# A change to a kernel

A Trainium2 kernel in raw Bass. Each change is traced through the code before it is run; then its result is given, and at the end why.

## The inputs

From the reference program:

~~~python
kernel_name = 'mk_adj_ffn_d4_adj_r2_8b2232'
~~~

The reference program's inputs, by name, type and shape:

~~~text
x: float32 [64, 128, 128]
adj: float32 [64, 128, 128]
L0_gnn_W_rel: float32 [128, 128]
L0_gnn_b_rel: float32 [128]
L0_gnn_W_root: float32 [128, 128]
L0_gnn_ln_gamma: float32 [128]
L0_gnn_ln_beta: float32 [128]
L0_ffn_U_i: float32 [128, 128]
L0_ffn_V_i: float32 [128, 128]
L0_ffn_b_i: float32 [128]
L0_ffn_U_f: float32 [128, 128]
L0_ffn_V_f: float32 [128, 128]
L0_ffn_b_f: float32 [128]
L0_ffn_U_c: float32 [128, 128]
L0_ffn_V_c: float32 [128, 128]
L0_ffn_b_c: float32 [128]
L0_ffn_U_o: float32 [128, 128]
L0_ffn_V_o: float32 [128, 128]
L0_ffn_b_o: float32 [128]
L1_gnn_weight: float32 [256, 128]
L1_gnn_bias: float32 [128]
L1_ffn_Wr: float32 [128, 8]
L1_ffn_br: float32 [8]
L1_ffn_W1: float32 [8, 128, 256]
L1_ffn_b1: float32 [8, 256]
L1_ffn_W2: float32 [8, 256, 128]
L1_ffn_b2: float32 [8, 128]
L1_ffn_gamma: float32 [128]
L1_ffn_beta: float32 [128]
L2_gnn_Wq: float32 [128, 128]
L2_gnn_Wk: float32 [128, 128]
L2_gnn_Wv: float32 [128, 128]
L2_gnn_Wo: float32 [128, 128]
L2_gnn_bo: float32 [128]
L2_ffn_Wr: float32 [128, 8]
L2_ffn_W1s: float32 [128, 512]
L2_ffn_b1s: float32 [512]
L2_ffn_W2s: float32 [512, 128]
L2_ffn_b2s: float32 [128]
L2_ffn_W1p: float32 [8, 128, 512]
L2_ffn_b1p: float32 [8, 512]
L2_ffn_W2p: float32 [8, 512, 128]
L2_ffn_b2p: float32 [8, 128]
L3_gnn_weight: float32 [128, 128]
L3_gnn_bias: float32 [128]
L3_ffn_router_w: float32 [32, 128]
L3_ffn_router_b: float32 [32]
L3_ffn_W1: float32 [32, 128, 32]
L3_ffn_b1: float32 [32, 32]
L3_ffn_W2: float32 [32, 32, 128]
L3_ffn_b2: float32 [32, 128]
~~~

## The kernel

This version passes the check below. Parts that the changes do not touch are left out, as marked.

~~~python
import concourse.bass as bass
from concourse import mybir
from contextlib import ExitStack
FP32 = mybir.dt.float32
INT32 = mybir.dt.int32
UINT32 = mybir.dt.uint32
ALU = mybir.AluOpType
ACT = mybir.ActivationFunctionType
AX = mybir.AxisListType
P = 128
B, T, H = 64, 128, 128
G = 4
NG = B // G
GW = G * T
# ... lines 15 to 21 left out
HP = 32
HC = P // HP
NC = HEADS // HC
E2, F2 = 8, 512
# ... lines 26 to 32 left out
def pipelined(eng, n, parts):
    depth = max(lag for lag, _ in parts)
    first = depth + 2 + depth % 2
# ... lines 36 to 47 left out
def in_turn(n, parts):
    depth = max(lag for lag, _ in parts)
    for j in range(n + depth):
        for lag, emit in parts:
            if 0 <= j - lag < n:
                emit(j - lag)
def unrolled(n, parts):
    in_turn(n, [(lag, lambda i, emit=emit: emit(i, i % 2, i // 2)) for lag, emit in parts])
def reused(eng, sem, i, lag, per=1):
    if isinstance(i, int) and i < lag:
        return
    eng.wait_ge(sem, (i - (lag - 1)) * per)
def program(nc, a, out):
    ctx = ExitStack()
    with ctx:
# ... lines 63 to 68 left out
        def lb(name, shape, dt=FP32):
            return layers[0].enter_context(nc.sbuf_tensor(name, shape, dt))
# ... lines 71 to 76 left out
        def sems(phase, names):
            release()
            held.extend(nc.alloc_semaphore(name=f"{phase}_{n}") for n in names.split())
            return type("Signals", (), dict(zip(names.split(), held)))
        X = sb("X", [P, B * H])
        AT = sb("AT", [P, B * T])
        FEAT = sb("FEAT", [P, B * T])
        AUX = sb("AUX", [P, B * T + B])
        EXP = sb("EXP", [P, 6144])
        BANKS = ctx.enter_context(nc.psum_tensor("BANKS", [P, 8, 512], FP32))
        PS = [BANKS[:, k, :] for k in range(8)]
        ident = sb("ident", [P, P])
# ... lines 89 to 94 left out
        MV = sb("MV", [P, 2, G, 2])
        RS = sb("RS", [P, 2, 5, G])
# ... lines 97 to 107 left out
        POS = sb("POS", [P, 2, B], INT32)
        def cols(t, i, w=GW, at=0, n=None):
            n = w if n is None else n
            return t[:, i * w + at:i * w + at + n] if isinstance(i, int) else t[:, bass.ds(i * w + at, n)]
        def tile(t, k):
            return t[:, k * T:(k + 1) * T]
# ... lines 114 to 138 left out
        def normalise(v, i, par, dst, mv, rs, row, s_done):
            for k in range(G):
                last = v.tensor_scalar(tile(dst[:, par], k), cols(X, i, GW, k * H, H), mv[:, par, k, 0:1],
                                       rs[:, par, row, k:k + 1], ALU.subtract, ALU.mult)
            last.then_inc(s_done, 1)
        def transpose4(pe, ps, src, s_done):
            for k in range(G):
                last = pe.transpose(tile(ps, k), tile(src, k), ident[:])
            last.then_inc(s_done, 1)
# ... lines 148 to 175 left out
        with nc.Block() as block:
            @block.sync
            def _(sp):
                def load(i, par, half):
# ... lines 180 to 208 left out
            def _(pool):
                def dev(i, par, half):
# ... lines 211 to 221 left out
                def dev2(i, par, half):
# ... lines 223 to 379 left out
        with nc.Block() as block:
            @block.sync
            def _(sp):
# ... lines 383 to 385 left out
                def load(i, par, half):
# ... lines 387 to 391 left out
            def _(pool):
# ... lines 393 to 396 left out
                def dev(i, par, half):
                    inverse_deviation(pool, i, par, MV, RS, s.mv, s.var, s.rstd)
                def dev2(i, par, half):
# ... lines 400 to 402 left out
            def _(v):
                def rows(i, par, half):
# ... lines 405 to 504 left out
        R = lb("R", [B, 18, E1])
# ... lines 506 to 522 left out
        with nc.Block() as block:
# ... lines 524 to 562 left out
            def _(v):
# ... lines 564 to 616 left out
                v.tensor_scalar(ONEH1[:], PS[3][0:E1, 2 * B:4 * B], PIDX1[0:E1, 0:1], None, ALU.is_equal).then_inc(s.oneh, 1)
# ... lines 618 to 623 left out
        s = sems("ex1", "w0 w1 w2 w3 h_ps gelu y_ps fb bet m1 z raw mv var rstd n x1")
# ... lines 625 to 630 left out
        with nc.Block() as block:
            @block.sync
            def _(sp):
                def load(i):
# ... lines 635 to 641 left out
            def _(pool):
# ... lines 643 to 646 left out
                def beta(i):
                    if i % G == 0:
                        x = cols(X, i // G).rearrange("p (b h) -> p b h", b=G)
                        pool.tensor_tensor(x, x, bet[:].unsqueeze(1).to_broadcast([P, G, H]), ALU.add).then_inc(s.bet, 1)
                def dev(i):
                    par = i % 2
                    pool.wait_ge(s.mv, i + 1)
                    pool.tensor_tensor(RSB[:, par, 0, 0:1], MVB[:, par, 0, 1:2], epsilon[:, 0:1], ALU.add).then_inc(s.var, 1)
                    pool.wait_ge(s.var, i + 1)
                    pool.tensor_tensor(RSB[:, par, 1, 0:1], RSB[:, par, 0, 0:1], mhalf[:, 0:1], ALU.pow).then_inc(s.rstd, 1)
# ... lines 657 to 659 left out
            def _(pe):
                def up(i):
# ... lines 662 to 667 left out
                    last.then_inc(s.h_ps, 1)
                def down(i):
# ... lines 670 to 673 left out
                    pe.wait_ge(s.gelu, i + 1)
# ... lines 675 to 679 left out
                    last.then_inc(s.y_ps, 1)
# ... lines 681 to 683 left out
            def _(act):
                def gelu(i):
                    act.wait_ge(s.h_ps, i + 1)
# ... lines 687 to 691 left out
                    last.then_inc(s.gelu, 1)
                def first(i):
                    act.wait_ge(s.y_ps, i + 1)
                    reused(act, s.z, i, 2)
                    act.activation(M1[:, i % 2, 0:H], tile(PS[2 + i % 2], 0), ACT.Copy, scale=WBC[:, 2 * i:2 * i + 1]).then_inc(s.m1, 1)
                in_turn(B, [(0, gelu), (1, first)])
            @block.vector
            def _(v):
# ... lines 700 to 704 left out
                def stats(i):
                    v.wait_ge(s.z, i + 1)
                    v.bn_stats(STATSB[:, i % 2, 0, :], Z1[:, i % 4, :]).then_inc(s.raw, 1)
                def aggr(i):
                    wait_apart(v, s.raw, i + 1)
                    v.bn_aggr(MVB[:, i % 2, 0, :], STATSB[:, i % 2, 0, :]).then_inc(s.mv, 1)
# ... lines 711 to 713 left out
                def residual(i):
                    v.wait_ge(s.rstd, i + 1)
# ... lines 716 to 722 left out
        s = sems("l2a", "w zero raw mv var rstd xn x_ps xT keep v_ps v x1 scaled")
# ... lines 724 to 729 left out
        with nc.Block() as block:
# ... lines 731 to 744 left out
            def _(pool):
# ... lines 746 to 748 left out
                def dev(i, par, half):
                    inverse_deviation(pool, i, par, MV, RS, s.mv, s.var, s.rstd)
                def keep(i, par, half):
                    pool.wait_ge(s.xT, i + 1)
                    pool.tensor_copy(cols(FEAT, i), WB[:, par]).then_inc(s.keep, 1)
                    pool.wait_ge(s.xn, i + 1)
                    x = cols(X, i).rearrange("p (b h) -> p b h", b=G)
                    pool.tensor_tensor(x, x, bo_b[:].unsqueeze(1).to_broadcast([P, G, H]), ALU.add).then_inc(s.x1, 1)
# ... lines 757 to 759 left out
            def _(v):
                def stats(i, par, half):
                    statistics(v, i, par, STATS, MV, s.raw, s.mv)
                def norm(i, par, half):
                    v.wait_ge(s.rstd, i + 1)
# ... lines 765 to 767 left out
                v.tensor_scalar(WqP[:], WqP[:], float(HD) ** -0.5, None, ALU.mult).then_inc(s.scaled, 1)
                pipelined(v, NG, [(1, norm), (0, stats)])
            @block.tensor
            def _(pe):
                def xT(i, par, half):
                    pe.wait_ge(s.xn, i + 1)
# ... lines 774 to 784 left out
            def _(act):
                def xT(i, par, half):
                    act.wait_ge(s.x_ps, i + 1)
                    reused(act, s.keep, i, 2)
                    reused(act, s.v_ps, i, 2)
                    act.copy(WB[:, par], PS[0]).then_inc(s.xT, 1)
                def values(i, par, half):
                    act.wait_ge(s.v_ps, i + 1)
                    act.copy(cols(VAL, i), PS[1]).then_inc(s.v, 1)
                pipelined(act, NG, [(2, values), (1, xT)])
        s = sems("att", "zero qk_ps qk score top ex pT pTa vp pv inv ot y x1")
# ... lines 796 to 802 left out
        with nc.Block() as block:
# ... lines 804 to 813 left out
            def _(pe):
# ... lines 815 to 821 left out
                def scores(i, par, half):
                    pe.wait_ge(s.qk, i + 1)
                    reused(pe, s.ex, i, 1, 2)
                    for j in range(HC):
                        rows = slice(HP * j, HP * (j + 1))
# ... lines 827 to 831 left out
                def transpose(i, par, half):
                    for k in range(2):
                        if not isinstance(i, int) or i >= 1:
                            pe.wait_ge(s.pTa, 2 * i)
                            if not isinstance(i, int) or i >= 2:
                                pe.wait_ge(s.x1, i - 1)
                        pe.wait_ge(s.ex, 2 * i + k + 1)
                        for n in range(4):
                            last = pe.transpose(tile(PS[4 + k], n), tile(EXS[:, par], 4 * k + n), ident[:])
                        last.then_inc(s.pT, 1)
                def product(i, par, half):
                    pe.wait_ge(s.vp, i + 1)
                    reused(pe, s.ot, i, 1)
                    for k in range(NC):
                        pe.wait_ge(s.pTa, 2 * i + k + 1)
                        for what in range(2):
                            for n in range(HC):
# ... lines 849 to 851 left out
                                last = pe.matmul(PS[7][HP * n:HP * (n + 1), at:at + T], lhsT,
                                                 tile(PTA[:, par], 4 * k + n), start=True, stop=True)
                    last.then_inc(s.pv, 1)
                def output(i, par, half):
# ... lines 856 to 859 left out
                    for k in range(NC):
                        last = pe.matmul(PS[4][:, 0:H], OT[:, par, k * T:(k + 1) * T], WoP[:, k, :],
# ... lines 862 to 865 left out
            def _(act):
                def qk(i, par, half):
                    act.wait_ge(s.qk_ps, i + 1)
                    reused(act, s.score, i, 2, 2)
                    act.copy(QKS[:, par], PS[6]).then_inc(s.qk, 1)
                def exps(i, par, half):
                    reused(act, s.pT, i, 2, 2)
                    for k in range(2):
                        act.wait_ge(s.top, 2 * i + k + 1)
# ... lines 875 to 878 left out
                        last.then_inc(s.ex, 1)
                pipelined(act, B, [(1, exps), (0, qk)])
            @block.vector
            def _(v):
                def tops(i, par, half):
                    reused(v, s.ex, i, 2, 2)
                    for k in range(2):
                        v.wait_ge(s.score, 2 * i + k + 1)
                        v.tensor_reduce(NEGMAX[:, par, 4 * k:4 * k + 4].rearrange("p (j c) -> p j c", j=2),
                                        BANKS[:, 2 * k:2 * k + 2, 0:NC * T].rearrange("p j (c t) -> p j c t", c=NC),
                                        AX.X, ALU.max, negate=True).then_inc(s.top, 1)
                def weigh(i, par, half):
                    reused(v, s.pv, i, 2)
                    for k in range(2):
                        v.wait_ge(s.pT, 2 * i + k + 1)
                        adj = cols(AT, i, T).unsqueeze(1).to_broadcast([P, 4, T])
                        v.scalar_tensor_tensor(PTA[:, par, 4 * k * T:4 * (k + 1) * T].rearrange("p (n t) -> p n t", n=4),
                                               adj, ADJ_EPS, PS[4 + k].rearrange("p (n t) -> p n t", n=4),
                                               ALU.add, ALU.mult).then_inc(s.pTa, 1)
                def divide(i, par, half):
                    v.wait_ge(s.pv, i + 1)
                    v.reciprocal(INV[:, par, 0:NC * T], PS[7][:, NC * T:2 * NC * T]).then_inc(s.inv, 1)
                    v.wait_ge(s.inv, i + 1)
                    reused(v, s.y, i, 2)
                    v.tensor_tensor(OT[:, par, 0:NC * T], PS[7][:, 0:NC * T], INV[:, par, 0:NC * T], ALU.mult).then_inc(s.ot, 1)
                def add(i, par, half):
                    v.wait_ge(s.y, i + 1)
# ... lines 906 to 913 stand in the diff
        IDX = lb("IDX", [P, 2, G, 8], UINT32)
        IDXG = lb("IDXG", [P, 2, G, 2])
        TH = lb("TH", [P, 2, 2, G])
        OH = lb("OH", [P, NG, G, 2, E2])
        PFA = lb("PFA", [P, NG, G, 2])
        MR = lb("MR", [P, 4, G, E2])
        MS = lb("MS", [P, E2])
        CAR = lb("CAR", [P, 4, E2])
        RB = lb("RB", [P, G, E2])
        PP = lb("PP", [P, G, 2, E2])
        EBASE = lb("EBASE", [P, G, E2])
        UPPER = lb("UPPER", [P, P])
        b1_2 = lb("b1_2", [P, C2])
# ... lines 927 to 942 stand in the diff
            @block.sync
            def _(sp):
                sp.dma_start(wr2[:], a["L2_ffn_Wr"]).then_inc(s.w, 16)
# ... lines 946 to 985 stand in the diff
                    for k in range(G):
                        last = pe.matmul(PS[1][:, k * E2:(k + 1) * E2], tile(WB[:, i % 2], k), wr2[:], start=True, stop=True)
                    last.then_inc(s.lg_ps, 1)
                def up(i):
                    if i == 0:
                        pe.wait_ge(load_sh, 3 * 16)
                    for c in range(C2):
                        u = i * C2 + c
                        reused(pe, s.gelu, u, 2)
                        pe.matmul(PS[2 + c % 2], W1_sh[:, c * P:(c + 1) * P], WB[:, i % 2], start=True, stop=True
                                  ).then_inc(s.h_ps, 1)
                def down(i):
                    pe.wait_ge(s.gelu, (i + 1) * C2)
                    reused(pe, s.add, i, 2)
                    for k in range(G):
                        for c in range(C2):
                            last = pe.matmul(tile(PS[4 + i % 2], k), HSH[:, i % 2, c * GW + k * T:c * GW + (k + 1) * T],
                                             W2_sh[:, c, :], start=(c == 0), stop=(c == C2 - 1))
                    last.then_inc(s.y, 1)
                def rank(i):
                    pe.wait_ge(s.m, i + 1)
                    if i:
                        pe.wait_ge(s.car, i)
                        pe.wait_ge(s.rb, i)
                    dst = PS[6][:, 0:G * E2]
                    pe.matmul(dst, UPPER[:], MR[:, i % 4].rearrange("p g e -> p (g e)"), start=True, stop=False, skip_group_check=True)
                    for k in range(G - 1):
                        rest = MR[:, i % 4, k, :].unsqueeze(1).to_broadcast([P, G - 1 - k, E2])
                        pe.matmul(PS[6][:, (k + 1) * E2:G * E2].rearrange("p (g e) -> p g e", e=E2), ones[:], rest,
                                  start=False, stop=False, skip_group_check=True)
                    before = CAR[:, i % 4, :].unsqueeze(1).to_broadcast([P, G, E2])
# ... lines 1017 to 1023 stand in the diff
                def xT(i):
                    act.wait_ge(s.x_ps, i + 1)
# ... lines 1026 to 1031 stand in the diff
                    reused(act, s.y, i, 2)
                    for c in range(C2):
                        act.wait_ge(s.h_ps, i * C2 + c + 1)
                        act.activation(HSH[:, i % 2, c * GW:(c + 1) * GW], PS[2 + c % 2], ACT.Gelu,
                                       bias=b1_2[:, c:c + 1]).then_inc(s.gelu, 1)
# ... lines 1037 to 1051 stand in the diff
                    v.tensor_copy(LG[:, par].rearrange("p g e -> p (g e)"), PS[1][:, 0:G * E2]).then_inc(s.lg, 1)
                    wait_apart(v, s.lg, i + 1)
                    for k in range(G):
                        last = v.max(TOP[:, par, k, :], LG[:, par, k, :])
                    last.then_inc(s.top, 1)
                    wait_apart(v, s.top, i + 1)
                    reused(v, s.th, i, 2)
                    v.tensor_tensor(TH[:, par, 0, :], TOP[:, par, :, 1], TOP[:, par, :, 0], ALU.subtract).then_inc(s.d, 1)
                    for k in range(G):
                        last = v.max_index(IDX[:, par, k, :], TOP[:, par, k, :], LG[:, par, k, :])
                    last.then_inc(s.idx, 1)
                def choice(i):
                    par, ring = i % 2, i % 4
                    v.wait_ge(s.idx, i + 1)
                    v.tensor_copy(IDXG[:, par], IDX[:, par, :, 0:2]).then_inc(s.idf, 1)
                    v.wait_ge(s.th, i + 1)
                    v.tensor_scalar(GATES[:, 0, G * i:G * i + G], TH[:, par, 1, :], -0.5, 0.5, ALU.mult, ALU.add)
                    v.tensor_scalar(GATES[:, 1, G * i:G * i + G], TH[:, par, 1, :], 0.5, 0.5, ALU.mult, ALU.add).then_inc(s.w2, 1)
                    v.wait_ge(s.idf, i + 1)
                    v.tensor_tensor(OH[:, i], iota8[:].unsqueeze(1).unsqueeze(1).to_broadcast([P, G, 2, E2]),
                                    IDXG[:, par].unsqueeze(3).to_broadcast([P, G, 2, E2]), ALU.is_equal).then_inc(s.oh, 1)
                    v.wait_ge(s.oh, i + 1)
                    reused(v, s.rk, i, 3)
                    v.tensor_tensor(MR[:, ring], OH[:, i, :, 0, :], OH[:, i, :, 1, :], ALU.add).then_inc(s.m, 1)
                    v.wait_ge(s.m, i + 1)
                    v.reduce_sum(MS[:], MR[:, ring].rearrange("p g e -> p e g"), AX.X).then_inc(s.ms, 1)
                    v.wait_ge(s.ms, i + 1)
                    v.tensor_tensor(CAR[:, (i + 1) % 4, :], CAR[:, ring, :], MS[:], ALU.add).then_inc(s.car, 1)
                def place(i):
                    v.wait_ge(s.rk, i + 1)
                    v.tensor_tensor(RB[:].rearrange("p g e -> p (g e)"), PS[6][:, 0:G * E2],
                                    EBASE[:].rearrange("p g e -> p (g e)"), ALU.add).then_inc(s.rb, 1)
                    v.wait_ge(s.rb, i + 1)
                    v.tensor_tensor(PP[:], OH[:, i], RB[:].unsqueeze(2).to_broadcast([P, G, 2, E2]), ALU.mult).then_inc(s.pp, 1)
                    v.wait_ge(s.pp, i + 1)
                    v.reduce_sum(PFA[:, i], PP[:], AX.X).then_inc(s.pf, 1)
                    v.wait_ge(s.pf, i + 1)
                    v.tensor_copy(POS[:, :, G * i:G * i + G].rearrange("p n g -> p g n"), PFA[:, i]).then_inc(s.pos, 1)
# ... lines 1090 to 1113 stand in the diff
        AI = lb("AI", [P, E2], INT32)
        BI = lb("BI", [P, E2], INT32)
        NTF = lb("NTF", [P, E2])
        TRI = lb("TRI", [P, E2, E2])
        CUP = lb("CUP", [P, E2, E2])
        CUM = lb("CUM", [P, E2])
        PIDX = lb("PIDX", [P, 1])
        EOF = lb("EOF", [P, NT2])
        EOFI = lb("EOFI", [P, NT2], INT32)
        ROWI = lb("ROWI", [P, NT2], INT32)
        with nc.Block() as block:
            @block.gpsimd
            def _(pool):
                pool.iota(TT, [[1, NT2]], base=0, channel_multiplier=0, allow_small_or_imprecise_dtypes=True)
                pool.iota(PIDX[:], [[0, 1]], base=0, channel_multiplier=1, allow_small_or_imprecise_dtypes=True)
                pool.memset(TRI[:], 1.0).then_inc(s.b0, 1)
# ... lines 1130 to 1160 stand in the diff
                pe.wait_ge(s.oneh, 1)
                for c in range(C2):
                    last = pe.matmul(PS[6 + c // 2][:, (c % 2) * 256:(c % 2) * 256 + NT2], B1P[:, c * P:(c + 1) * P], ONEH[0:E2, :],
                                     start=True, stop=True)
                last.then_inc(s.bb, 1)
# ... lines 1166 to 1178 stand in the diff
                    e = pe.value_load(EOFI[0:1, t:t + 1], min_val=0, max_val=E2 - 1)
                    pe.wait_ge(s.gelu, t + 1)
                    reused(pe, s.y, t, 2)
                    for c in range(C2):
                        last = pe.matmul(PS[4 + t % 2][:, 0:H], tile(HR[:, t % R_H], c),
# ... lines 1184 to 1190 stand in the diff
            def _(act):
                def gelu(t):
                    act.wait_ge(s.h_ps, t + 1)
                    reused(act, s.y_ps, t, R_H)
                    for c in range(C2):
                        last = act.activation(tile(HR[:, t % R_H], c), tile(PS[2 + t % 2], c), ACT.Gelu,
                                              bias=BT[:, c, t:t + 1])
                    last.then_inc(s.gelu, 1)
                act.wait_ge(s.bt, 1)
                in_turn(NT2, [(1, gelu)])
            @block.vector
            def _(v):
                v.wait_ge(s.tot, 1)
                v.tensor_tensor(ZROW[:], PS[7][:, 0:E2], EBASE[:, 0, :], ALU.add).then_inc(s.zr, 1)
                v.tensor_scalar(AI[:], PS[7][:, 0:E2], float(P - 1), None, ALU.add).then_inc(s.ai, 1)
                v.wait_ge(s.ai, 1)
                v.tensor_scalar(BI[:], AI[:], 7, None, ALU.arith_shift_right).then_inc(s.bi, 1)
                v.wait_ge(s.bi, 1)
                v.tensor_copy(NTF[:], BI[:]).then_inc(s.nt, 1)
                v.wait_ge(s.nt, 1)
                v.wait_ge(s.tri, 1)
                v.tensor_tensor(CUP[:], TRI[:], NTF[:].unsqueeze(1).to_broadcast([P, E2, E2]), ALU.mult).then_inc(s.cu, 1)
                v.wait_ge(s.cu, 1)
                v.reduce_sum(CUM[:], CUP[:], AX.X).then_inc(s.cu, 1)
                v.wait_ge(s.cu, 2)
                v.tensor_tensor(GE, TT.unsqueeze(2).to_broadcast([P, NT2, E2]), CUM[:].unsqueeze(1).to_broadcast([P, NT2, E2]),
                                ALU.is_ge).then_inc(s.ge, 1)
                v.wait_ge(s.ge, 1)
                v.reduce_sum(TOE, GE, AX.X).then_inc(s.sel, 1)
                v.tensor_tensor(PRP, GE, NTF[:].unsqueeze(1).to_broadcast([P, NT2, E2]), ALU.mult).then_inc(s.prp, 1)
                v.wait_ge(s.prp, 1)
                v.reduce_sum(PREV, PRP, AX.X).then_inc(s.prv, 1)
                v.wait_ge(s.sel, 1)
                v.tensor_scalar(EOF[:], TOE, float(E2 - 1), None, ALU.min).then_inc(s.ex, 1)
                v.wait_ge(s.prv, 1)
                v.tensor_tensor(DD, TT, PREV, ALU.subtract).then_inc(s.dd, 1)
                v.wait_ge(s.ex, 1)
                v.tensor_scalar(ONEH, EOF[:], PIDX[:, 0:1], None, ALU.is_equal).then_inc(s.oneh, 1)
                v.tensor_copy(EOFI[:], EOF[:]).then_inc(s.ex, 1)
                v.wait_ge(s.dd, 1)
                v.tensor_scalar(DD, DD, float(P), None, ALU.mult).then_inc(s.dd, 1)
                v.wait_ge(s.dd, 2)
                v.scalar_tensor_tensor(ROWF, TOE, float(CAP2), DD, ALU.mult, ALU.add).then_inc(s.row, 1)
# ... lines 1234 to 1240 stand in the diff
                v.tensor_copy(BT[:, 2:4, :], PS[7].rearrange("p (c t) -> p c t", c=2)[:, :, 0:NT2]).then_inc(s.bt, 1)
                def xT(t):
                    v.wait_ge(s.t_ps, t + 1)
                    reused(v, s.h_ps, t, 3)
                    v.tensor_copy(XTI[:, t % 3, :], PS[t % 2][:, 0:P]).then_inc(s.xT, 1)
                def result(t):
                    e = v.value_load(EOFI[0:1, t:t + 1], min_val=0, max_val=E2 - 1)
                    v.wait_ge(s.y_ps, t + 1)
                    if t >= R_OUT:
# ... lines 1250 to 1270 stand in the diff
        s_got = (s.got0, s.got1, s.got2)
        GOT = EXP[:, 0:3 * 2 * GW].rearrange("p (a n k) -> p a n k", a=3, n=2)
        dw = lb("dw", [H, H])
        dwn = lb("dwn", [H, H])
        w3 = lb("w3", [H, H])
        b3g = lb("b3g", [H, 1])
        rw3 = lb("rw3", [H, E3])
        rb3 = lb("rb3", [P, E3])
# ... lines 1279 to 1284 left out
        HOT_T = AUX[0:E3, 0:B * T]
        b2_3 = lb("b2_3", [E3, H])
        NONE = -1e30
        with nc.Block() as block:
            @block.sync
            def _(sp):
                sp.dma_start(w3[:], a["L3_gnn_weight"]).then_inc(s.w, 16)
                sp.dma_start(b3g[:], column(a["L3_gnn_bias"])).then_inc(s.w, 16)
# ... lines 1293 to 1310 stand in the diff
                    inverse_deviation(pool, i, par, MVB, RSB, s.mv2, s.var2, s.rstd2)
# ... lines 1312 to 1318 stand in the diff
                    pe.wait_ge(s.xn, i + 1)
                    reused(pe, s.xT, i, 1)
                    transpose4(pe, PS[0], WA[:, par], s.x_ps)
                def support(i, par, half):
                    pe.wait_ge(s.xT, i + 1)
                    reused(pe, s.sw, i, 1)
                    for k in range(G):
                        last = pe.matmul(tile(PS[1], k), tile(WB[:, par], k), dw[:], start=True, stop=True)
                    last.then_inc(s.sw_ps, 1)
                def conv(i, par, half):
                    pe.wait_ge(s.sw, i + 1)
                    reused(pe, s.relu, i, 1)
                    for k in range(G):
                        last = pe.matmul(tile(PS[2], k), tile(WC2[:, par], k), cols(AT, i, GW, k * T, T),
# ... lines 1333 to 1342 left out
                def logits(i, par, half):
                    pe.wait_ge(s.f, i + 1)
                    reused(pe, s.lg, i, 1)
                    for k in range(G):
                        last = pe.matmul(PS[5][:, k * E3:(k + 1) * E3], tile(WF[:, par], k), rw3[:], start=True, stop=True)
                    last.then_inc(s.lg_ps, 1)
                def hot(i, par, half):
                    pe.wait_ge(s.hot, i + 1)
                    reused(pe, s.hot_T, i, 1)
                    for k in range(G):
                        last = pe.transpose(PS[6][0:E3, k * T:(k + 1) * T], HOT[:, par, k, :], ident[:])
# ... lines 1354 to 1356 left out
                pipelined(pe, NG, [(2, conv), (1, xT), (4, logits), (1, support), (2, back), (3, feat), (5, hot)])
            @block.scalar
            def _(act):
                def xT(i, par, half):
                    act.wait_ge(s.x_ps, i + 1)
                    reused(act, s.sw_ps, i, 2)
                    act.copy(WB[:, par], PS[0]).then_inc(s.xT, 1)
                def support(i, par, half):
                    act.wait_ge(s.sw_ps, i + 1)
                    reused(act, s.conv, i, 2)
                    act.copy(WC2[:, par], PS[1]).then_inc(s.sw, 1)
# ... lines 1368 to 1371 left out
                def feat(i, par, half):
                    act.wait_ge(s.f_ps, i + 1)
                    reused(act, s.keep, i, 2)
                    reused(act, s.lg_ps, i, 2)
                    act.copy(WF[:, par], PS[4]).then_inc(s.f, 1)
                def hot(i, par, half):
                    act.wait_ge(s.hT_ps, i + 1)
                    act.copy(cols(HOT_T, i), PS[6][0:E3, :]).then_inc(s.hot_T, 1)
                act.wait_ge(s.w, 5 * 16)
                pipelined(act, NG, [(2, relu), (1, xT), (1, support), (3, feat), (5, hot)])
# ... lines 1382 to 1388 stand in the diff
                            x = cols(X, b, H)
                            last = v.scalar_tensor_tensor(x, GOT[:, i % 3, n, k * H:(k + 1) * H], GATES[:, n, b:b + 1], x,
                                                          ALU.mult, ALU.add)
                        last.then_inc((s.half, s.used)[n], 1)
                        v.wait_ge((s.half, s.used)[n], i + 1)
                def stats(i, par, half):
                    statistics(v, i, par, STATS, MV, s.raw, s.mv)
                def norm(i, par, half):
                    v.wait_ge(s.rstd, i + 1)
                    reused(v, s.x_ps, i, 2)
                    normalise(v, i, par, WA, MV, RS, 1, s.xn)
                def add(i, par, half):
                    v.wait_ge(s.back, i + 1)
                    v.tensor_tensor(cols(X, i), cols(X, i), PS[3], ALU.add).then_inc(s.x1, 1)
                    wait_apart(v, s.x1, i + 1)
                    statistics(v, i, par, STATSB, MVB, s.raw2, s.mv2)
                def norm2(i, par, half):
                    v.wait_ge(s.rstd2, i + 1)
                    reused(v, s.f_ps, i, 2)
                    normalise(v, i, par, WE, MVB, RSB, 1, s.xn2)
                def top(i, par, half):
                    v.wait_ge(s.lg_ps, i + 1)
                    v.tensor_tensor(LG3[:, par], PS[5][:, 0:G * E3].rearrange("p (g e) -> p g e", g=G),
                                    rb3[:].unsqueeze(1).to_broadcast([P, G, E3]), ALU.add).then_inc(s.lg, 1)
                    wait_apart(v, s.lg, i + 1)
                    for k in range(G):
                        last = v.max(TOP3[:, par, k, :], LG3[:, par, k, :])
                    last.then_inc(s.top, 1)
                    wait_apart(v, s.top, i + 1)
                    for k in range(G):
                        last = v.max_index(IDX3[:, par, k, :], TOP3[:, par, k, :], LG3[:, par, k, :])
                    last.then_inc(s.idx, 1)
                    v.wait_ge(s.idx, i + 1)
                    v.tensor_copy(IDXG3[:, par], IDX3[:, par]).then_inc(s.idf, 1)
                    v.wait_ge(s.idf, i + 1)
# ... lines 1424 to 1428 left out
                v.tensor_scalar(dw[:], w3[:], SPARSITY, None, ALU.is_gt).then_inc(s.pos, 1)
                v.tensor_scalar(dwn[:], w3[:], -SPARSITY, None, ALU.is_lt).then_inc(s.neg, 1)
                v.wait_ge(s.neg, 1)
                v.wait_ge(s.pos, 1)
                v.tensor_tensor(w3[:], dw[:], dwn[:], ALU.subtract).then_inc(s.dw, 1)
                v.wait_ge(s.dw, 1)
                v.tensor_scalar(dw[:], w3[:], SPARSITY, None, ALU.mult).then_inc(s.dws, 1)
                v.wait_ge(s.g1, 1)
                unrolled(NG, [(3, norm2), (1, norm), (0, combine), (0, stats), (2, add), (4, top)])
        s = sems("ex3", "w gb g1 g2 h_ps h hid y back x1")
# ... lines 1439 to 1443 left out
        with nc.Block() as block:
# ... lines 1445 to 1451 left out
            def _(pool):
                pool.wait_ge(s.gb, 16)
                pool.affine_select(out=GATE, in_=GATE, compare_op=ALU.is_ge, fill=NONE, base=0, pattern=[[1, HID]],
                                   channel_multiplier=-F3).then_inc(s.g1, 1)
                pool.wait_ge(s.g1, 1)
                pool.affine_select(out=GATE, in_=GATE, compare_op=ALU.is_ge, fill=NONE, base=F3 - 1, pattern=[[-1, HID]],
                                   channel_multiplier=F3).then_inc(s.g2, 1)
            @block.tensor
            def _(pe):
                def up(i, c):
# ... lines 1462 to 1465 left out
                    pe.matmul(bank, GATE[:, c * P:(c + 1) * P], cols(HOT_T, i), start=False, stop=True).then_inc(s.h_ps, 1)
# ... lines 1467 to 1492 left out
            def _(act):
                def hidden(i, c):
                    u = i * C3 + c
                    act.wait_ge(s.h_ps, u + 1)
# ... lines 1497 to 1503 left out
                def result(i, par):
# ... lines 1505 to 1511 left out
            def _(v):
                def add(i, par, half):
                    v.wait_ge(s.back, i + 1)
                    v.tensor_tensor(cols(X, i), cols(X, i), PS[6], ALU.add).then_inc(s.x1, 1)
                pipelined(v, NG, [(0, add)])
        s = sems("out", "stored")
        out_v = out.rearrange("(g b) t h -> g t b h", b=G)
        with nc.Block() as block:
            @block.sync
            def _(sp):
                for g in range(0, NG, 4):
                    sp.dma_start(out.rearrange("b t h -> t b h")[:, G * g:G * (g + 4), :],
                                 X[:, g * GW:(g + 4) * GW].rearrange("p (b h) -> p b h", h=H)).then_inc(s.stored, 16)
                sp.wait_ge(s.stored, 16 * (NG // 4))
# ... lines 1526 to 1548 left out
~~~

## The check

Each version is built for the chip and then run in the instruction-level simulator with its race detector on. The run must end, and the outputs must be finite and agree with the reference within bounds. A version can fail by a data race, a semaphore race, a deadlock, NaN or inf, wrong values, a read of memory that it has not written, or a refusal by the build. The simulator fills memory that was never written with NaN and refuses most reads of bytes that still belong to an earlier tile. The race detector takes semaphore waits and drains, with what follows from them, as order. Queue order serves between TensorE's matmuls and transposes, except in the row-tile case below; on another engine it does not order a compute instruction's write after an earlier compute instruction's read, whatever the distance. It also counts as data races, when nothing orders them, two engines on one PSUM bank and 32-partition quadrant, reads included; two matmuls from different row tiles of one tiling mode into one bank and quadrant; and two Pool instructions in which different Q7 cores both read or both write the same 16 partitions, the cores being counted from each operand's start partition. A wait on an engine's compute instruction covers its earlier compute instructions. Most reads of SBUF or PSUM bytes last written under another tensor's name are refused, padding included.

## Change 1, to the kernel above

~~~diff
--- before.py
+++ after.py
@@ -906,8 +906,8 @@
                     v.tensor_tensor(cols(X, i, H), cols(X, i, H), PS[4][:, 0:H], ALU.add).then_inc(s.x1, 1)
                 pipelined(v, B, [(1, tops), (2, weigh), (2, divide), (3, add)])
         layer()
-        s = sems("rt2", "w blank ctab raw mv var rstd xn x_ps xT lg_ps lg top idx idf d th w2 oh m ms car rk rb pp pf pos sent "
-                        "h_ps gelu y add")
+        s = sems("rt2", "w blank ctab raw mv var rstd xn x_ps xT lg_ps lg top idx idf d th w2 oh m ms car rk rb pp pf pos ids twin sent "
+                        "sent0 sent1 sent2 sent3 sent4 sent5 sent6 h_ps gelu y add")
         wr2 = lb("wr2", [H, E2])
         LG = lb("LG", [P, 2, G, E2])
         TOP = lb("TOP", [P, 2, G, 8])
@@ -927,16 +927,21 @@
         B1P = lb("B1P", [E2, F2])
         B2BC = lb("B2BC", [P, E2, H])
         B2SH = lb("B2SH", [P, H])
-        W1_2 = AUX[:, 0:E2 * F2].rearrange("p (e f) -> p e f", e=E2)
+        ROW2 = H + 1
+        R_SEND = 7
+        s_sent = (s.sent0, s.sent1, s.sent2, s.sent3, s.sent4, s.sent5, s.sent6)
+        OUTBOX = FEAT[:, 0:R_SEND * 2 * G * ROW2].rearrange("p (a n k w) -> p a n k w", a=R_SEND, n=2, k=G)
+        OUTBOX_I = FEAT[:, 0:R_SEND * 2 * G * ROW2].bitcast(INT32).rearrange("p (a n k w) -> p a n k w", a=R_SEND, n=2, k=G)
+        IDS = lb("IDS", [P, 2, B], INT32)
         W2_2 = AUX[:, E2 * F2:2 * E2 * F2].rearrange("p (c d) -> p c d", d=H)
         W1_sh, W2_sh = WC[:, 0], WC[:, 1].rearrange("p (c d) -> p c d", d=H)
         HSH = EXP[:, 0:2 * C2 * GW].rearrange("p (a n) -> p a n", a=2)
         CAP2 = B * T + P
-        NONE2 = lb("NONE2", [P, H])
+        NONE2 = lb("NONE2", [P, ROW2])
         ROWS2 = E2 * CAP2 + E2 * P
-        sent2 = nc.dram_tensor("scratch_sent2", (ROWS2, H), FP32, kind="Internal").ap()
+        sent2 = nc.dram_tensor("scratch_sent2", (ROWS2, ROW2), FP32, kind="Internal").ap()
         NT2 = 2 * B * T // P + E2
-        made2 = nc.dram_tensor("scratch_made2", (NT2 * P, H), FP32, kind="Internal").ap()
+        made2 = nc.dram_tensor("scratch_made2", (2 * B * T + P, H), FP32, kind="Internal").ap()
         load_sh = ctx.enter_context(nc.semaphore("load_sh"))
         load_e2 = ctx.enter_context(nc.semaphore("load_e2"))
         with nc.Block() as block:
@@ -946,40 +951,46 @@
                 sp.dma_start(W1_sh, a["L2_ffn_W1s"]).then_inc(load_sh, 16)
                 sp.dma_start(W2_sh, a["L2_ffn_W2s"].rearrange("(c p) d -> p c d", p=P)).then_inc(load_sh, 16)
                 sp.dma_start(b1_2[:], a["L2_ffn_b1s_T"]).then_inc(load_sh, 16)
-                sp.dma_start(W1_2, a["L2_ffn_W1p"].rearrange("e d f -> d e f")).then_inc(load_e2, 16)
                 sp.dma_start(W2_2, a["L2_ffn_W2p"].rearrange("e (c p) d -> p (e c) d", p=P)).then_inc(load_e2, 16)
                 sp.dma_start(B1P[:], a["L2_ffn_b1p"]).then_inc(load_e2, 16)
                 sp.dma_start(B2BC[:].rearrange("p e d -> p (e d)"),
                              a["L2_ffn_b2p"].rearrange("e d -> (e d)").partition_broadcast(P)).then_inc(load_e2, 16)
                 sp.dma_start(B2SH[:], a["L2_ffn_b2s"].partition_broadcast(P)).then_inc(load_e2, 16)
-                sp.wait_ge(s.ctab, 2)
+                sp.wait_ge(s.ctab, 4)
                 for k in range(E2):
                     sp.dma_start(sent2[E2 * CAP2 + k * P:E2 * CAP2 + (k + 1) * P, :], NONE2[:]).then_inc(s.blank, 16)
-                sp.wait_ge(s.blank, E2 * 16)
+                sp.wait_ge(s.blank, 1 + E2 * 16)
             @block.gpsimd
             def _(pool):
                 pool.iota(EBASE[:], [[0, G], [CAP2, E2]], base=0, channel_multiplier=0, allow_small_or_imprecise_dtypes=True)
-                pool.memset(NONE2[:], 0.0)
+                pool.memset(NONE2[:], 0.0).then_inc(s.blank, 1)
                 pool.memset(CAR[:, 0, :], 0.0).then_inc(s.ctab, 1)
+                pool.iota(IDS[:], [[B * T, 2], [T, B]], base=0, channel_multiplier=1).then_inc(s.ctab, 1)
+                pool.wait_ge(s.blank, 1)
+                pool.iota(NONE2[:, H:ROW2].bitcast(INT32), [[0, 1]], base=2 * B * T, channel_multiplier=1).then_inc(s.ctab, 1)
                 pool.affine_select(out=UPPER[:], in_=ones[:], compare_op=ALU.is_gt, fill=0.0, base=0,
                                    pattern=[[1, P]], channel_multiplier=-1).then_inc(s.ctab, 1)
                 def dev(i):
                     inverse_deviation(pool, i, i % 2, MV, RS, s.mv, s.var, s.rstd)
                 def send(i):
                     pool.wait_ge(s.pos, i + 1)
+                    pool.wait_ge(s.twin, i + 1)
                     for k in range(G):
                         b = G * i + k
                         for n in range(2):
                             pool.indirect_dma_start(out=sent2, out_offset=bass.IndirectOffsetOnAxis(ap=POS[:, n, b:b + 1], axis=0),
-                                                    in_=cols(FEAT, b, H), in_offset=None).then_inc(s.sent, 16)
-                in_turn(NG, [(0, dev), (7, send)])
-                pool.wait_ge(s.sent, 2 * B * 16)
+                                                    in_=OUTBOX[:, i % R_SEND, n, k, :], in_offset=None).then_inc(s_sent[i % R_SEND], 16)
+                in_turn(NG, [(0, dev), (6, send)])
+                for r in range(R_SEND):
+                    pool.wait_ge(s_sent[r], 2 * G * 16 * len(range(r, NG, R_SEND)))
             @block.tensor
             def _(pe):
                 def xT(i):
                     pe.wait_ge(s.xn, i + 1)
                     reused(pe, s.xT, i, 1)
-                    transpose4(pe, PS[0], cols(FEAT, i), s.x_ps)
+                    for k in range(G):
+                        last = pe.transpose(tile(PS[0], k), OUTBOX[:, i % R_SEND, 0, k, 0:H], ident[:])
+                    last.then_inc(s.x_ps, 1)
                 def logits(i):
                     pe.wait_ge(s.xT, i + 1)
                     reused(pe, s.lg, i, 1)
@@ -1017,7 +1028,7 @@
                     pe.matmul(dst.rearrange("p (g e) -> p g e", e=E2), ones[:], before,
                               start=False, stop=True, skip_group_check=True).then_inc(s.rk, 1)
                 pe.wait_ge(s.w, 16)
-                pe.wait_ge(s.ctab, 2)
+                pe.wait_ge(s.ctab, 4)
                 in_turn(NG, [(1, xT), (2, logits), (2, up), (5, rank), (3, down)])
             @block.scalar
             def _(act):
@@ -1026,6 +1037,9 @@
                     reused(act, s.h_ps, i, 2, C2)
                     reused(act, s.lg_ps, i, 2)
                     act.copy(WB[:, i % 2], PS[0]).then_inc(s.xT, 1)
+                def twin(i):
+                    act.wait_ge(s.xn, i + 1)
+                    act.copy(OUTBOX[:, i % R_SEND, 1, :, 0:H], OUTBOX[:, i % R_SEND, 0, :, 0:H]).then_inc(s.twin, 1)
                 def gelu(i):
                     if i == 0:
                         act.wait_ge(load_sh, 3 * 16)
@@ -1037,15 +1051,21 @@
                 def th(i):
                     act.wait_ge(s.d, i + 1)
                     act.activation(TH[:, i % 2, 1, :], TH[:, i % 2, 0, :], ACT.Tanh, scale=0.5).then_inc(s.th, 1)
-                in_turn(NG, [(1, xT), (3, th), (2, gelu)])
+                in_turn(NG, [(1, xT), (3, th), (2, gelu), (2, twin)])
             @block.vector
             def _(v):
                 def stats(i):
                     statistics(v, i, i % 2, STATS, MV, s.raw, s.mv)
                 def norm(i):
+                    slot, par = i % R_SEND, i % 2
                     v.wait_ge(s.rstd, i + 1)
-                    normalise(v, i, 0, cols(FEAT, i).rearrange("p (o n) -> p o n", o=1), MV[:, i % 2:i % 2 + 1],
-                              RS[:, i % 2:i % 2 + 1], 1, s.xn)
+                    if i >= R_SEND:
+                        v.wait_ge(s_sent[slot], 2 * G * 16 * (i // R_SEND))
+                    v.tensor_copy(OUTBOX_I[:, slot, :, :, H], IDS[:, :, G * i:G * i + G]).then_inc(s.ids, 1)
+                    for k in range(G):
+                        last = v.tensor_scalar(OUTBOX[:, slot, 0, k, 0:H], cols(X, G * i + k, H), MV[:, par, k, 0:1],
+                                               RS[:, par, 1, k:k + 1], ALU.subtract, ALU.mult)
+                    last.then_inc(s.xn, 1)
                 def top(i):
                     par = i % 2
                     v.wait_ge(s.lg_ps, i + 1)
@@ -1090,24 +1110,24 @@
                 def add(i):
                     v.wait_ge(s.y, i + 1)
                     v.tensor_tensor(cols(X, i), cols(X, i), PS[4 + i % 2], ALU.add).then_inc(s.add, 1)
-                v.wait_ge(s.ctab, 2)
+                v.wait_ge(s.ctab, 4)
                 in_turn(NG, [(1, norm), (0, stats), (3, top), (6, place), (4, choice), (4, add)])
-        s = sems("ex2", "tot sh zr blank w1 b0 ai bi nt tri cu ge sel prp prv dd row ex oneh bb bt b2 tab in0 in1 in2 in3 in4 in5 t_ps xT h_ps "
-                        "gelu y_ps y out0 out1 out2 out3")
-        R_IN, R_OUT, R_H = 6, 4, 3
-        s_in = (s.in0, s.in1, s.in2, s.in3, s.in4, s.in5)
-        s_out = (s.out0, s.out1, s.out2, s.out3)
+        s = sems("ex2", "tot sh zr blank b0 ai bi nt tri cu ge sel prp prv dd row ex oneh bb bt b2 tab in0 in1 in2 in3 in4 in5 t_ps xT h_ps "
+                        "gelu y_ps y out0 out1 out2 out3 out4 out5 out6 out7 w1a w1b w1c w1d in6 in7")
+        R_IN, R_OUT, R_H, R_W = 8, 8, 3, 4
+        s_in = (s.in0, s.in1, s.in2, s.in3, s.in4, s.in5, s.in6, s.in7)
+        s_out = (s.out0, s.out1, s.out2, s.out3, s.out4, s.out5, s.out6, s.out7)
+        s_w1 = (s.w1a, s.w1b, s.w1c, s.w1d)
         room = lambda at, n: EXP[:, at:at + n]
-        XI = FEAT[:, 0:R_IN * H].rearrange("p (a n) -> p a n", a=R_IN)
-        XTI = FEAT[:, 1024:1024 + 3 * P].rearrange("p (a n) -> p a n", a=3)
-        YO = FEAT[:, 2048:2048 + R_OUT * H].rearrange("p (a n) -> p a n", a=R_OUT)
+        XI = FEAT[:, 0:R_IN * ROW2].rearrange("p (a n) -> p a n", a=R_IN)
+        XI_I = FEAT[:, 0:R_IN * ROW2].bitcast(INT32).rearrange("p (a n) -> p a n", a=R_IN)
+        XTI = FEAT[:, 1100:1100 + 3 * P].rearrange("p (a n) -> p a n", a=3)
+        YO = FEAT[:, 1500:1500 + R_OUT * H].rearrange("p (a n) -> p a n", a=R_OUT)
         HR = FEAT[:, 4096:4096 + R_H * F2].rearrange("p (a n) -> p a n", a=R_H)
-        W1R = FEAT[:, 6144:6144 + 3 * F2].rearrange("p (a n) -> p a n", a=3)
+        W1R = FEAT[:, 6144:6144 + R_W * F2].rearrange("p (a n) -> p a n", a=R_W)
         GE = room(0, NT2 * E2).rearrange("p (t e) -> p t e", e=E2)
         PRP = room(1200, NT2 * E2).rearrange("p (t e) -> p t e", e=E2)
         TT = room(2400, NT2)
-        SHIFT = lb("SHIFT", [P, E2])
-        SHT = room(3700, 2 * B)
         PREV, TOE, DD, ROWF, ONEH = (room(2600 + 200 * k, NT2) for k in range(5))
         BT = room(4096, C2 * NT2).rearrange("p (c t) -> p c t", c=C2)
         ZROW = lb("ZROW", [P, E2], INT32)
@@ -1130,31 +1150,32 @@
                 pool.wait_ge(s.b0, 1)
                 pool.affine_select(out=TRI[:], in_=TRI[:], compare_op=ALU.is_ge, fill=0.0, base=0,
                                    pattern=[[1, E2], [-1, E2]], channel_multiplier=0).then_inc(s.tri, 1)
-                def first(t):
-                    e = pool.value_load(EOFI[0:1, t:t + 1], min_val=0, max_val=E2 - 1)
-                    reused(pool, s.h_ps, t, 3)
-                    pool.tensor_copy(W1R[:, t % 3, :], W1_2[:, bass.ds(e, 1), :].rearrange("p a f -> p (a f)")).then_inc(s.w1, 1)
-                pool.wait_ge(load_e2, 5 * 16)
-                pool.wait_ge(s.tab, 1)
-                in_turn(NT2, [(0, first)])
+                def send(t):
+                    pool.wait_ge(s.y, t + 1)
+                    pool.indirect_dma_start(out=made2, out_offset=bass.IndirectOffsetOnAxis(ap=XI_I[:, t % R_IN, H:ROW2], axis=0),
+                                            in_=YO[:, t % R_OUT, :], in_offset=None).then_inc(s_out[t % R_OUT], 16)
+                in_turn(NT2, [(0, send)])
+                for k in range(R_OUT):
+                    pool.wait_ge(s_out[k], 16 * (NT2 // R_OUT))
             @block.sync
             def _(sp):
                 def load(t):
                     r = sp.value_load(ROWI[0:1, t:t + 1], min_val=0, max_val=ROWS2 - P)
-                    reused(sp, s.t_ps, t, R_IN)
+                    if t >= R_IN:
+                        sp.wait_ge(s_out[t % R_OUT], 16 * (t // R_OUT))
                     sp.dma_start(XI[:, t % R_IN, :], sent2[bass.ds(r, P), :]).then_inc(s_in[t % R_IN], 16)
-                def store(t):
-                    sp.wait_ge(s.y, t + 1)
-                    sp.dma_start(made2[t * P:(t + 1) * P, :], YO[:, t % R_OUT, :]).then_inc(s_out[t % R_OUT], 16)
+                def first(t):
+                    e = sp.value_load(EOFI[0:1, t:t + 1], min_val=0, max_val=E2 - 1)
+                    reused(sp, s.h_ps, t, R_W)
+                    sp.dma_start(W1R[:, t % R_W, :], a["L2_ffn_W1p"][bass.ds(e, 1)].rearrange("o d f -> (o d) f")
+                                 ).then_inc(s_w1[t % R_W], 16)
                 sp.wait_ge(s.zr, 1)
                 for e in range(E2):
                     r = sp.value_load(ZROW[0:1, e:e + 1], min_val=0, max_val=ROWS2 - P)
                     sp.dma_start(sent2[bass.ds(r, P), :], NONE2[:]).then_inc(s.blank, 16)
                 sp.wait_ge(s.tab, 1)
                 sp.wait_ge(s.blank, E2 * 16)
-                in_turn(NT2, [(0, load), (4, store)])
-                for k in range(R_OUT):
-                    sp.wait_ge(s_out[k], 16 * (NT2 // R_OUT))
+                in_turn(NT2, [(0, load), (1, first)])
             @block.tensor
             def _(pe):
                 pe.matmul(PS[7][:, 0:E2], ones[:], CAR[:, NG % 4, :], start=True, stop=True).then_inc(s.tot, 1)
@@ -1166,13 +1187,13 @@
                 def turn(t):
                     pe.wait_ge(s_in[t % R_IN], 16 * (t // R_IN + 1))
                     reused(pe, s.xT, t, 2)
-                    pe.transpose(PS[t % 2][:, 0:P], XI[:, t % R_IN, :], ident[:]).then_inc(s.t_ps, 1)
+                    pe.transpose(PS[t % 2][:, 0:P], XI[:, t % R_IN, 0:H], ident[:]).then_inc(s.t_ps, 1)
                 def up(t):
                     pe.wait_ge(s.xT, t + 1)
-                    pe.wait_ge(s.w1, t + 1)
+                    pe.wait_ge(s_w1[t % R_W], 16 * (t // R_W + 1))
                     reused(pe, s.gelu, t, 2)
                     for c in range(C2):
-                        last = pe.matmul(tile(PS[2 + t % 2], c), W1R[:, t % 3, c * P:(c + 1) * P],
+                        last = pe.matmul(tile(PS[2 + t % 2], c), W1R[:, t % R_W, c * P:(c + 1) * P],
                                          XTI[:, t % 3, :], start=True, stop=True)
                     last.then_inc(s.h_ps, 1)
                 def down(t):
@@ -1184,7 +1205,7 @@
                                          W2_2.rearrange("p c d -> p (c d)")[:, bass.ds(e * F2 + c * H, H)],
                                          start=(c == 0), stop=(c == C2 - 1))
                     last.then_inc(s.y_ps, 1)
-                pe.wait_ge(load_e2, 5 * 16)
+                pe.wait_ge(load_e2, 4 * 16)
                 pe.wait_ge(s.tab, 1)
                 in_turn(NT2, [(0, turn), (1, up), (2, down)])
             @block.scalar
@@ -1234,7 +1255,7 @@
                 v.wait_ge(s.ex, 2)
                 v.wait_ge(s.row, 1)
                 v.tensor_copy(ROWI[:], ROWF).then_inc(s.tab, 1)
-                v.wait_ge(load_e2, 5 * 16)
+                v.wait_ge(load_e2, 4 * 16)
                 v.tensor_tensor(B2BC[:], B2BC[:], B2SH[:].unsqueeze(1).to_broadcast([P, E2, H]), ALU.add).then_inc(s.b2, 1)
                 v.wait_ge(s.bb, 1)
                 v.tensor_copy(BT[:, 0:2, :], PS[6].rearrange("p (c t) -> p c t", c=2)[:, :, 0:NT2])
@@ -1250,21 +1271,8 @@
                         v.wait_ge(s_out[t % R_OUT], 16 * (t // R_OUT))
                     v.tensor_tensor(YO[:, t % R_OUT, :], PS[4 + t % 2][:, 0:H],
                                     B2BC[:].rearrange("p e d -> p (e d)")[:, bass.ds(e * H, H)], ALU.add).then_inc(s.y, 1)
-                def places():
-                    v.scalar_tensor_tensor(SHIFT[:], CUM[:], float(P), EBASE[:, 0, :], ALU.mult, ALU.subtract).then_inc(s.sh, 1)
-                    v.wait_ge(s.sh, 1)
-                    v.scalar_tensor_tensor(SHIFT[:], NTF[:], -float(P), SHIFT[:], ALU.mult, ALU.add).then_inc(s.sh, 1)
-                    v.wait_ge(s.sh, 2)
-                    rows = OH[:].rearrange("p i g n e -> p (i g n) e")
-                    v.tensor_tensor(rows, rows, SHIFT[:].unsqueeze(1).to_broadcast([P, 2 * B, E2]), ALU.mult).then_inc(s.sh, 1)
-                    v.wait_ge(s.sh, 3)
-                    v.reduce_sum(SHT, rows, AX.X).then_inc(s.sh, 1)
-                    v.wait_ge(s.sh, 4)
-                    v.tensor_tensor(SHT, SHT, PFA[:].rearrange("p i g n -> p (i g n)"), ALU.add).then_inc(s.sh, 1)
-                    v.wait_ge(s.sh, 5)
-                    v.tensor_copy(POS[:].rearrange("p n b -> p b n"), SHT.rearrange("p (b n) -> p b n", n=2))
                 v.wait_ge(s.b2, 1)
-                in_turn(NT2, [(0, xT), (2, result), (3, lambda t: places() if t == NT2 // 2 else None)])
+                in_turn(NT2, [(0, xT), (2, result)])
         layer()
         s = sems("l3", "w raw mv var rstd xn x_ps xT sw_ps sw conv relu back x1 raw2 mv2 var2 rstd2 xn2 f_ps f keep "
                        "lg_ps lg top idx idf hot hT_ps hot_T pos neg dw dws g1 g2 got0 got1 got2 half used")
@@ -1293,18 +1301,16 @@
                 sp.dma_start(rw3[:], a["L3_ffn_router_w_T"]).then_inc(s.w, 16)
                 sp.dma_start(rb3[:], a["L3_ffn_router_b"].partition_broadcast(P)).then_inc(s.w, 16)
                 sp.dma_start(b2_3[:], a["L3_ffn_b2"]).then_inc(s.w, 16)
+                def fetch(i):
+                    reused(sp, s.used, i, 3)
+                    for n in range(2):
+                        rows = made2[n * B * T + i * GW:n * B * T + (i + 1) * GW, :].rearrange("(k p) h -> p k h", k=G)
+                        sp.dma_start(GOT[:, i % 3, n, :].rearrange("p (k h) -> p k h", k=G), rows).then_inc(s_got[i % 3], 16)
+                in_turn(NG, [(0, fetch)])
             @block.gpsimd
             def _(pool):
                 pool.iota(iota32[:], [[1, E3]], base=0, channel_multiplier=0, allow_small_or_imprecise_dtypes=True
                           ).then_inc(s.g1, 1)
-                def fetch(i, par, half):
-                    reused(pool, s.used, i, 3)
-                    for n in range(2):
-                        for k in range(G):
-                            b = G * i + k
-                            pool.indirect_dma_start(out=GOT[:, i % 3, n, k * H:(k + 1) * H], out_offset=None, in_=made2,
-                                                    in_offset=bass.IndirectOffsetOnAxis(ap=POS[:, n, b:b + 1], axis=0)
-                                                    ).then_inc(s_got[i % 3], 16)
                 def dev(i, par, half):
                     inverse_deviation(pool, i, par, MV, RS, s.mv, s.var, s.rstd)
                 def dev2(i, par, half):
@@ -1312,7 +1318,7 @@
                 def keep(i, par, half):
                     pool.wait_ge(s.f, i + 1)
                     pool.tensor_copy(cols(FEAT, i), WF[:, par]).then_inc(s.keep, 1)
-                unrolled(NG, [(0, fetch), (2, dev), (4, dev2), (6, keep)])
+                unrolled(NG, [(1, dev), (3, dev2), (5, keep)])
             @block.tensor
             def _(pe):
                 def xT(i, par, half):
@@ -1382,7 +1388,7 @@
             @block.vector
             def _(v):
                 def combine(i, par, half):
-                    v.wait_ge(s_got[i % 3], 2 * G * 16 * (i // 3 + 1))
+                    v.wait_ge(s_got[i % 3], 2 * 16 * (i // 3 + 1))
                     for n in range(2):
                         for k in range(G):
                             b = G * i + k
~~~

### Trace

1. The diff in order.
- rt2 semaphores gain `ids`, `twin`, `sent0..6`. `W1_2` goes. `OUTBOX`/`OUTBOX_I` view FEAT, `IDS` is new, and `NONE2` and `sent2` rows grow to 129 words. `made2` becomes 16512 rows.
- rt2 SP drops the W1 load, waits `s.ctab` 4 and ends on `s.blank` 129. Pool adds iotas for `IDS` and the last column of `NONE2`, and sends from `OUTBOX` on seven semaphores at lag 6.
- rt2 PE transposes from `OUTBOX`. ACT adds `twin`. DVE `norm` copies ids and normalises into `OUTBOX`.
- ex2: rings are 8/8/3/4. Pool scatters results to `made2` by the ids in `XI_I`. SP loads W1 per tile. `places` goes.
- l3: SP fetches contiguously into `GOT`, Pool lags drop by one, and the `combine` count becomes 2*16 per turn.

2. Do the views fit? `OUTBOX` is 7*2*4*129 = 7224 words of FEAT's 8192. In ex2, XI is 8*129 = 1032, XTI 1100..1483, YO 1500..2523, HR 4096..5631, W1R 6144..8191. They are disjoint and inside FEAT. Semaphores number 41 and 48 in the two phases, and the Trainium skill's overview gives 256 per core. New SBUF is 512 B for `IDS` and 4 B for `NONE2`, less 32 B for `SHIFT`.

3. Is `NONE2` complete when sent? `memset(NONE2).then_inc(s.blank, 1)`, `wait_ge(s.blank, 1)`, then the iota. `ctab` counts CAR 1, IDS 2, NONE2 3, UPPER 4. SP waits for 4 before its eight DMAs, so no DMA can serve the Pool wait on `blank` 1. The total is 1+8*16 = 129, as waited. The DMA page of the Trainium skill advises a dedicated semaphore that is 0 at first DMA use and waits at multiples of 16; here it is 1. The printed arithmetic is sound, but this stays a small risk of refusal.

4. Ids. `IDS` = n*8192 + b*128 + p, at most 16383 and exact in fp32. `OUTBOX_I[:, slot, :, :, H]` is [P,2,4], as is `IDS[:, :, 4i:4i+4]`. `s.ids` is never waited, but `xn` comes from a later DVE instruction and covers it; `twin` waits `xn` and `send` waits `twin`. Blank rows hold 16384+p, within 16512 rows.

5. `OUTBOX` reuse. At i=7, slot 0, DVE waits `sent0 >= 128*1`. send(0) gives 4*2*16 = 128, and send(7) needs xn(7), so it cannot help. At i=14 the wait is 256, again exact. send(0) waited pos(0), whose chain back through rk, m, idx, lg_ps and xT ends after the transpose of slot 0, and it also waited twin(0). Overwriting the slot is ordered after all of its readers.

6. Could rt2 deadlock? norm(7) sits at DVE turn 8. It needs send(0), at Pool turn 6 after dev(6), which needs stats(6) at DVE turn 6. pos(0) comes from place(0) in that same DVE turn, fed by rank(0) at PE turn 5. rank(0) needs choice(0) at DVE turn 4. twin(0) is at ACT turn 2 after gelu(0), fed by up(0) at PE turn 2. Everything lies before DVE turn 8. For i=15, sent1 needs 256 from send(1) and send(8). send(8) is at Pool turn 14 and norm(15) at DVE turn 16. No cycle.

7. ex2 loads. NT2 = 136. load(8) waits `s_out[0] >= 16`, so send(0) has finished reading offsets and YO. Its chain through y, y_ps, gelu, h_ps, xT and t_ps covers turn(0). At t=135, slot 7 waits 16*16 and the final wait is 16*17. `first(t)` waits h_ps >= t-3, so up(t-4) is done with its slot, and `up` waits `16*(t//4+1)`. up(135) waits 16*34, which the last fill gives. SP issues load(t) then first(t-1); load(8) needs result 0, whose W1 came from first(0). No cycle.

8. Other ex2 operands. SP reads EOFI after `s.tab`, which the DVE raises after waiting `s.ex` 2. `load_e2` now has four DMAs (W2, B1P, B2BC, B2SH), matching every 4*16. `made2` is FP32 and so is YO, so there is no cast. The ids cross as raw words, with the columns 0:H transpose excluding them.

9. Are all `made2` rows read in l3 written? Each (n, b, p) is sent once and its tile scattered once, so rows 0..16383 are covered. fetch(i) reads `n*8192 + 512i + k*128 + p`, the right token into partition p, block k. `combine` waits 32 per turn from two DMAs, and fetch(i) waits used >= i-2. The Pool lags 1/3/5 follow DVE turns: dev(i) after stats(i), dev2(i) after add(i) at turn i+2. Both stay orderable, and RS is rewritten only after norm(i-2).

10. Can two scatters name one DRAM row? Used tiles number the sum of ceil(n_e/128). With eight partly filled experts this lies between 129 and 135, and it is 128 only if all counts divide evenly. For any later t, TOE is 8 and the row is 8*CAP2 + 128*(t - used), a whole blank tile with ids 16384..16511. Tile 135 is such a tile. If used is about 132, tiles 132 to 135 all scatter into those same 128 rows.

11. Does anything order them? send(134) and send(135) each wait only `s.y`. Their completions go to `s_out[6]` and `s_out[7]`. Only tiles eight apart are ordered, through load's wait on `s_out`. Between 134 and 135 no completion is waited. The DMA page states that two DMAs, even through the same queue, are not ordered and that the completion semaphore is the ordering. The last used tile, if partial, also carries id 16384 onward in its padding and meets its blank neighbour. With 128 used tiles the eight blank tiles collide with each other instead. If used were 135, tile 134's padding and tile 135 would meet. A collision therefore occurs for any routing.

12. Would values suffer? Rows 16384.. are never fetched, so outputs stay right. The conflict is a DRAM write against a DRAM write. The baseline's scatters to `sent2` went to distinct rows, so its passing says nothing about whether repeated indexed rows are tracked.

13. Weighing. Slots, counts and the new dataflow close. What remains is the unordered overlap of `send` scatters on the dump rows of `made2`, present on every routing, plus the lesser mixed use of `s.blank`. If the detector follows indexed rows in DRAM, a data race is the first failure; if it does not, the version should pass with correct values. The forecast leans narrowly to the race.

Verdict before the run: it fails with a data race (chance of passing: 46 in 100).

### Result

The version failed with a data race.

~~~text
RaceCondition: Single-core race (core 0)
WRITE(scratch_made2) without proper synchronization with prior op WRITE(scratch_made2) that updates ex2_out3 to 272, but this WRITE only waited on ex2_out3 >= 256 since its last clear or decrement (65 increments before that are not counted). Both are SDMA packets (numbered per (queue, engine) ring, over the whole run, in the order their producers registered them): prior is packet #259 on SWDGE queue 0 (qPoolDynamic) engine 12; current is packet #260 on SWDGE queue 0 (qPoolDynamic) engine 0: different SDMA engines of one queue, and nothing but a waited semaphore orders packets across engines. R [cut]
Prior Instruction I-17649 :  PL DMACopy out=[dt.float32@scratch_made2_set:[[128, 16512], [1, 128]]] in=[dt.float32@FEAT_set+1884:[[8192, 128], [1, 128]], dt.int32@FEAT_set+515:[[8192, 128], [1, 1]], R[Pool_last_index_17647]] queue=qPoolDynamic mode=Copy oob_is_err=True cce_op=AluOpType.bypass single_packet=False ant_dge_precooked=False  update:S[ex2_out3]+=16
Current Instruction I-17653 :  PL DMACopy out=[dt.float32@scratch_made2_set:[[128, 16512], [1, 128]]] in=[dt.float32@FEAT_set+2012:[[8192, 128], [1, 128]], dt.int32@FEAT_set+644:[[8192, 128], [1, 1]], R[Pool_last_index_17651]] queue=qPoolDynamic mode=Copy oob_is_err=True cce_op=AluOpType.bypass single_packet=False ant_dge_precooked=False  update:S[ex2_out4]+=16
~~~

## Trying a fix

Steps 10 and 11 found it: `ex2_out3` at 272 is send(131), and `ex2_out4` is send(132), whose slot-3 history reaches only 256. Their ids meet in the shared 128 dump rows of `made2`. Every blank tile and every expert's padding needs its own rows.

~~~diff
--- before.py
+++ after.py
@@ -938,9 +938,10 @@
         HSH = EXP[:, 0:2 * C2 * GW].rearrange("p (a n) -> p a n", a=2)
         CAP2 = B * T + P
-        NONE2 = lb("NONE2", [P, ROW2])
+        NONE2 = AUX[:, 0:2 * E2 * ROW2].rearrange("p (a w) -> p a w", a=2 * E2)
+        NONE2_I = AUX[:, 0:2 * E2 * ROW2].bitcast(INT32).rearrange("p (a w) -> p a w", a=2 * E2)
         ROWS2 = E2 * CAP2 + E2 * P
         sent2 = nc.dram_tensor("scratch_sent2", (ROWS2, ROW2), FP32, kind="Internal").ap()
         NT2 = 2 * B * T // P + E2
-        made2 = nc.dram_tensor("scratch_made2", (2 * B * T + P, H), FP32, kind="Internal").ap()
+        made2 = nc.dram_tensor("scratch_made2", (2 * B * T + 2 * E2 * P, H), FP32, kind="Internal").ap()
         load_sh = ctx.enter_context(nc.semaphore("load_sh"))
         load_e2 = ctx.enter_context(nc.semaphore("load_e2"))
@@ -959,14 +960,14 @@
                 sp.wait_ge(s.ctab, 4)
                 for k in range(E2):
-                    sp.dma_start(sent2[E2 * CAP2 + k * P:E2 * CAP2 + (k + 1) * P, :], NONE2[:]).then_inc(s.blank, 16)
+                    sp.dma_start(sent2[E2 * CAP2 + k * P:E2 * CAP2 + (k + 1) * P, :], NONE2[:, k, :]).then_inc(s.blank, 16)
                 sp.wait_ge(s.blank, 1 + E2 * 16)
             @block.gpsimd
             def _(pool):
                 pool.iota(EBASE[:], [[0, G], [CAP2, E2]], base=0, channel_multiplier=0, allow_small_or_imprecise_dtypes=True)
-                pool.memset(NONE2[:], 0.0).then_inc(s.blank, 1)
+                pool.memset(AUX[:, 0:2 * E2 * ROW2], 0.0).then_inc(s.blank, 1)
                 pool.memset(CAR[:, 0, :], 0.0).then_inc(s.ctab, 1)
                 pool.iota(IDS[:], [[B * T, 2], [T, B]], base=0, channel_multiplier=1).then_inc(s.ctab, 1)
                 pool.wait_ge(s.blank, 1)
-                pool.iota(NONE2[:, H:ROW2].bitcast(INT32), [[0, 1]], base=2 * B * T, channel_multiplier=1).then_inc(s.ctab, 1)
+                pool.iota(NONE2_I[:, :, H], [[P, 2 * E2]], base=2 * B * T, channel_multiplier=1).then_inc(s.ctab, 1)
                 pool.affine_select(out=UPPER[:], in_=ones[:], compare_op=ALU.is_gt, fill=0.0, base=0,
                                    pattern=[[1, P]], channel_multiplier=-1).then_inc(s.ctab, 1)
@@ -1173,5 +1174,5 @@
                 for e in range(E2):
                     r = sp.value_load(ZROW[0:1, e:e + 1], min_val=0, max_val=ROWS2 - P)
-                    sp.dma_start(sent2[bass.ds(r, P), :], NONE2[:]).then_inc(s.blank, 16)
+                    sp.dma_start(sent2[bass.ds(r, P), :], NONE2[:, E2 + e, :]).then_inc(s.blank, 16)
                 sp.wait_ge(s.tab, 1)
                 sp.wait_ge(s.blank, E2 * 16)
~~~

Blank tile k now names rows from 16384+128k and expert e's padding rows from 16384+128(8+e), so no two scatters share a row, for any routing. The sixteen variants take 2064 words of `AUX` that `W1_2` vacated; `W2_2` starts at word 4096. Counts stay the same. The remaining risks are a left-out user of those `AUX` words, a refusal of the strided iota, and a fault in the layer 3 phase that the race hid. Chance of passing: 83 in 100.

The patched version passed the check.

The run confirms that separate dump rows end the race and that nothing behind it fails; on a chip the patched version was not run. The patch cures the fault and adds no wait, giving up dump space in `made2` and the vacated words of `AUX`. It assumed that no left-out line uses those words. "needs its own rows" is too strong: waiting for the previous send's completion would also order the writes.

## Why change 1 failed

The rule comes from the message and agrees with the Trainium skill's DMA page: sharing a queue does not order packets on different SDMA engines, a waited completion semaphore does.

Before the change, `made2[t * P:(t + 1) * P, :]` gave each tile its own rows, so unordered stores never met.

On a chip the writes are equally unordered, but by the code `fetch` reads only rows 0 to 16383, so the outputs would not suffer. Not run.

The trace in hindsight. The forecast was right. Steps 10 and 11 decided it: shared dump ids, and completions that neighbouring sends never wait for.

Step 11 is false in "Only tiles eight apart are ordered": SP's in-turn waits in `load` order every distance of eight or more. Up to tile 133 distances six and seven are ordered too, because the DVE runs `xT(t + 2)`, which needs `load(t + 2)`, before `result(t)`. Neighbouring tiles stay unordered.

The result and the patched version's pass together settle step 12's doubt: the checker does follow indexed DRAM rows, since neighbouring scatters to distinct rows are still unordered there and pass. It also settles step 3's "small risk of refusal": the kernel was built and ran, and the patched version still waits `1 + E2 * 16`. Step 9's "RS is rewritten only after norm(i-2)" rested partly on the omitted helper `inverse_deviation`.

To carry over. When filler rows are scattered by a stored index, check whether two tiles in flight can carry the same dump index, and whether a completion wait orders their writes even though nobody reads those rows.
